# Middle phase of the preact conv kernel: ring of 21 tiles, product and squares folded into the pool sums, double-buffered norm weights and bias

A Trainium2 kernel in raw Bass, reviewed for correctness before it was run.

## The reference

~~~python
import numpy as np
import jax
import jax.numpy as jnp
def _softmax(x, axis=-1):
    return jax.nn.softmax(x, axis=axis)
def _gelu(x):
    return jax.nn.gelu(x, approximate=True)
def _silu(x):
    return jax.nn.silu(x)
def _sigmoid(x):
    return jax.nn.sigmoid(x)
def _layernorm(x, axis=-1, eps=1e-5):
    m = jnp.mean(x, axis=axis, keepdims=True)
    v = jnp.var(x, axis=axis, keepdims=True)
    return (x - m) / jnp.sqrt(v + eps)
def _scatter_add(tgt, idx, src, axis=0):
    return tgt.at[idx].add(src)
def _segment_sum(src, seg, n):
    return jax.ops.segment_sum(src, seg, n)
kernel_name = 'mk_conv_preact_d2_conv_nchw128_3c73a5'
def setup_inputs(seed: int = 0):
    np.random.seed(seed)
    _w = jnp.asarray
    def _rec_inputs():
        import jax
        import jax.numpy as jnp
        _gk = jax.random.key(seed)
        x = -7.109e-05 + 0.9999 * jax.random.normal(jax.random.fold_in(_gk, 1), (8, 128, 256, 256), jnp.float32)
        return x
    x = _rec_inputs()
    def _L0_conv_setup():
        import jax, jax.numpy as jnp
        import numpy as np
        B, C, H, W, O = (8, 128, 256, 256, 128)
        key = jax.random.key(seed)
        k1, k2, k3, k4 = jax.random.split(key, 4)
        x = jax.random.normal(k1, (B, C, H, W), dtype=jnp.float32)
        theta_s = jax.random.uniform(k2, (C, 2), dtype=jnp.float32, minval=-1.0, maxval=1.0)
        w_dw = jax.random.normal(k3, (C,), dtype=jnp.float32) * 0.1
        w_pw = jax.random.normal(k4, (O, C), dtype=jnp.float32) * (1.0 / np.sqrt(C))
        return {'x': x, 'theta_s': theta_s, 'w_dw': w_dw, 'w_pw': w_pw}
    _L0_conv_all = _L0_conv_setup()
    _L0_conv_in = {k: v for k, v in _L0_conv_all.items() if k in ('theta_s', 'w_dw', 'w_pw', )}
    del _L0_conv_all
    def _L1_conv_setup():
        import jax, jax.numpy as jnp
        import numpy as np
        from jax import lax
        EPS = 1e-05
        def haar_dwt(x):
            B, C, H, W = x.shape
            xr = x.reshape(B, C, H // 2, 2, W // 2, 2)
            x00 = xr[:, :, :, 0, :, 0]
            x01 = xr[:, :, :, 0, :, 1]
            x10 = xr[:, :, :, 1, :, 0]
            x11 = xr[:, :, :, 1, :, 1]
            ll = (x00 + x01 + x10 + x11) * 0.5
            lh = (x00 + x01 - x10 - x11) * 0.5
            hl = (x00 - x01 + x10 - x11) * 0.5
            hh = (x00 - x01 - x10 + x11) * 0.5
            return (ll, lh, hl, hh)
        def haar_idwt(ll, lh, hl, hh):
            y00 = (ll + lh + hl + hh) * 0.5
            y01 = (ll + lh - hl - hh) * 0.5
            y10 = (ll - lh + hl - hh) * 0.5
            y11 = (ll - lh - hl + hh) * 0.5
            B, C, H, W = ll.shape
            top = jnp.stack([y00, y01], axis=-1)
            bot = jnp.stack([y10, y11], axis=-1)
            y = jnp.stack([top, bot], axis=3)
            return y.reshape(B, C, 2 * H, 2 * W)
        def conv1x1(x, w, b):
            return jnp.einsum('bchw,oc->bohw', x, w) + b[None, :, None, None]
        def batchnorm(x, g, b):
            mu = jnp.mean(x, axis=(0, 2, 3), keepdims=True)
            var = jnp.var(x, axis=(0, 2, 3), keepdims=True)
            xh = (x - mu) * lax.rsqrt(var + EPS)
            return xh * g[None, :, None, None] + b[None, :, None, None]
        def layernorm_chw(x, g, b):
            mu = jnp.mean(x, axis=(1, 2, 3), keepdims=True)
            var = jnp.var(x, axis=(1, 2, 3), keepdims=True)
            xh = (x - mu) * lax.rsqrt(var + EPS)
            return xh * g[None, :, None, None] + b[None, :, None, None]
        def dwconv3x3(x, w, b):
            C = x.shape[1]
            y = lax.conv_general_dilated(x, w, (1, 1), [(1, 1), (1, 1)], dimension_numbers=('NCHW', 'OIHW', 'NCHW'), feature_group_count=C)
            return y + b[None, :, None, None]
        gelu = lambda x: jax.nn.gelu(x, approximate=False)
        key = jax.random.key(seed)
        ks = jax.random.split(key, 16)
        C = 128
        B, H, W = (8, 256, 256)
        f = jnp.float32
        s = lambda k, shape, fan: jax.random.normal(k, shape, f) * (1.0 / np.sqrt(fan))
        return {'x': jax.random.normal(ks[0], (B, C, H, W), f), 'w_c1': s(ks[1], (C, 4 * C), 4 * C), 'b_c1': jnp.zeros((C,), f), 'bn1_g': jnp.ones((C,), f), 'bn1_b': jnp.zeros((C,), f), 'dw_w': s(ks[2], (C, 1, 3, 3), 9), 'dw_b': jnp.zeros((C,), f), 'gn_g': jnp.ones((C,), f), 'gn_b': jnp.zeros((C,), f), 'pw1_w': s(ks[3], (C, C), C), 'pw1_b': jnp.zeros((C,), f), 'pw2_w': s(ks[4], (C, C), C), 'pw2_b': jnp.zeros((C,), f), 'w_c2': s(ks[5], (4 * C, C), C), 'b_c2': jnp.zeros((4 * C,), f), 'bn2_g': jnp.ones((4 * C,), f), 'bn2_b': jnp.zeros((4 * C,), f)}
    _L1_conv_all = _L1_conv_setup()
    _L1_conv_in = {k: v for k, v in _L1_conv_all.items() if k in ('w_c1', 'b_c1', 'bn1_g', 'bn1_b', 'dw_w', 'dw_b', 'gn_g', 'gn_b', 'pw1_w', 'pw1_b', 'pw2_w', 'pw2_b', 'w_c2', 'b_c2', 'bn2_g', 'bn2_b', )}
    del _L1_conv_all
    return {
        "x": x,
        "L0_conv_theta_s": _L0_conv_in["theta_s"],
        "L0_conv_w_dw": _L0_conv_in["w_dw"],
        "L0_conv_w_pw": _L0_conv_in["w_pw"],
        "L1_conv_w_c1": _L1_conv_in["w_c1"],
        "L1_conv_b_c1": _L1_conv_in["b_c1"],
        "L1_conv_bn1_g": _L1_conv_in["bn1_g"],
        "L1_conv_bn1_b": _L1_conv_in["bn1_b"],
        "L1_conv_dw_w": _L1_conv_in["dw_w"],
        "L1_conv_dw_b": _L1_conv_in["dw_b"],
        "L1_conv_gn_g": _L1_conv_in["gn_g"],
        "L1_conv_gn_b": _L1_conv_in["gn_b"],
        "L1_conv_pw1_w": _L1_conv_in["pw1_w"],
        "L1_conv_pw1_b": _L1_conv_in["pw1_b"],
        "L1_conv_pw2_w": _L1_conv_in["pw2_w"],
        "L1_conv_pw2_b": _L1_conv_in["pw2_b"],
        "L1_conv_w_c2": _L1_conv_in["w_c2"],
        "L1_conv_b_c2": _L1_conv_in["b_c2"],
        "L1_conv_bn2_g": _L1_conv_in["bn2_g"],
        "L1_conv_bn2_b": _L1_conv_in["bn2_b"],
    }
def reference(x, L0_conv_theta_s, L0_conv_w_dw, L0_conv_w_pw, L1_conv_w_c1, L1_conv_b_c1, L1_conv_bn1_g, L1_conv_bn1_b, L1_conv_dw_w, L1_conv_dw_b, L1_conv_gn_g, L1_conv_gn_b, L1_conv_pw1_w, L1_conv_pw1_b, L1_conv_pw2_w, L1_conv_pw2_b, L1_conv_w_c2, L1_conv_b_c2, L1_conv_bn2_g, L1_conv_bn2_b):
    import jax
    import jax.numpy as jnp
    def _L0_conv_ref(x, theta_s, w_dw, w_pw):
        import jax, jax.numpy as jnp
        import numpy as np
        B, C, H, W, O = (8, 128, 256, 256, 128)
        b, c, h, w = x.shape
        xp = jnp.pad(x, ((0, 0), (0, 0), (1, 1), (1, 1)))
        hp, wp = (h + 2, w + 2)
        t = -theta_s
        ft = jnp.floor(t)
        dt = t - ft
        ft = ft.astype(jnp.int32)
        m = jnp.arange(1, h + 1)
        n = jnp.arange(1, w + 1)
        y0 = jnp.clip(m[None, :] + ft[:, 0:1], 0, hp - 1)
        y1 = jnp.clip(m[None, :] + ft[:, 0:1] + 1, 0, hp - 1)
        x0 = jnp.clip(n[None, :] + ft[:, 1:2], 0, wp - 1)
        x1 = jnp.clip(n[None, :] + ft[:, 1:2] + 1, 0, wp - 1)
        cidx = jnp.arange(c)[:, None, None]
        z1 = xp[:, cidx, y0[:, :, None], x0[:, None, :]]
        z2 = xp[:, cidx, y0[:, :, None], x1[:, None, :]]
        z3 = xp[:, cidx, y1[:, :, None], x0[:, None, :]]
        z4 = xp[:, cidx, y1[:, :, None], x1[:, None, :]]
        dy = dt[:, 0][None, :, None, None]
        dx = dt[:, 1][None, :, None, None]
        s = z1 * (1 - dy) * (1 - dx) + z2 * (1 - dy) * dx + z3 * dy * (1 - dx) + z4 * dy * dx
        s = s * w_dw[None, :, None, None]
        return jnp.einsum('bchw,oc->bohw', s, w_pw)
    def _L1_conv_ref(x, w_c1, b_c1, bn1_g, bn1_b, dw_w, dw_b, gn_g, gn_b, pw1_w, pw1_b, pw2_w, pw2_b, w_c2, b_c2, bn2_g, bn2_b):
        import jax, jax.numpy as jnp
        import numpy as np
        from jax import lax
        EPS = 1e-05
        def haar_dwt(x):
            B, C, H, W = x.shape
            xr = x.reshape(B, C, H // 2, 2, W // 2, 2)
            x00 = xr[:, :, :, 0, :, 0]
            x01 = xr[:, :, :, 0, :, 1]
            x10 = xr[:, :, :, 1, :, 0]
            x11 = xr[:, :, :, 1, :, 1]
            ll = (x00 + x01 + x10 + x11) * 0.5
            lh = (x00 + x01 - x10 - x11) * 0.5
            hl = (x00 - x01 + x10 - x11) * 0.5
            hh = (x00 - x01 - x10 + x11) * 0.5
            return (ll, lh, hl, hh)
        def haar_idwt(ll, lh, hl, hh):
            y00 = (ll + lh + hl + hh) * 0.5
            y01 = (ll + lh - hl - hh) * 0.5
            y10 = (ll - lh + hl - hh) * 0.5
            y11 = (ll - lh - hl + hh) * 0.5
            B, C, H, W = ll.shape
            top = jnp.stack([y00, y01], axis=-1)
            bot = jnp.stack([y10, y11], axis=-1)
            y = jnp.stack([top, bot], axis=3)
            return y.reshape(B, C, 2 * H, 2 * W)
        def conv1x1(x, w, b):
            return jnp.einsum('bchw,oc->bohw', x, w) + b[None, :, None, None]
        def batchnorm(x, g, b):
            mu = jnp.mean(x, axis=(0, 2, 3), keepdims=True)
            var = jnp.var(x, axis=(0, 2, 3), keepdims=True)
            xh = (x - mu) * lax.rsqrt(var + EPS)
            return xh * g[None, :, None, None] + b[None, :, None, None]
        def layernorm_chw(x, g, b):
            mu = jnp.mean(x, axis=(1, 2, 3), keepdims=True)
            var = jnp.var(x, axis=(1, 2, 3), keepdims=True)
            xh = (x - mu) * lax.rsqrt(var + EPS)
            return xh * g[None, :, None, None] + b[None, :, None, None]
        def dwconv3x3(x, w, b):
            C = x.shape[1]
            y = lax.conv_general_dilated(x, w, (1, 1), [(1, 1), (1, 1)], dimension_numbers=('NCHW', 'OIHW', 'NCHW'), feature_group_count=C)
            return y + b[None, :, None, None]
        gelu = lambda x: jax.nn.gelu(x, approximate=False)
        ll, lh, hl, hh = haar_dwt(x)
        h = jnp.concatenate([ll, lh, hl, hh], axis=1)
        h = gelu(batchnorm(conv1x1(h, w_c1, b_c1), bn1_g, bn1_b))
        res = h
        o = dwconv3x3(h, dw_w, dw_b)
        o = layernorm_chw(o, gn_g, gn_b)
        o = conv1x1(o, pw1_w, pw1_b)
        o = gelu(o)
        o = conv1x1(o, pw2_w, pw2_b)
        h = o + res
        h = gelu(batchnorm(conv1x1(h, w_c2, b_c2), bn2_g, bn2_b))
        C = h.shape[1] // 4
        return haar_idwt(h[:, :C], h[:, C:2 * C], h[:, 2 * C:3 * C], h[:, 3 * C:])
    def _gn(v, G=32, eps=1e-5):
        B_, C_, H_, W_ = v.shape
        g = v.reshape(B_, G, C_ // G, H_, W_)
        m = jnp.mean(g, axis=(2, 3, 4), keepdims=True)
        s = jnp.var(g, axis=(2, 3, 4), keepdims=True)
        return ((g - m) / jnp.sqrt(s + eps)).reshape(v.shape)
    def _ln_c(v, eps=1e-6):
        m = jnp.mean(v, axis=1, keepdims=True)
        s = jnp.var(v, axis=1, keepdims=True)
        return (v - m) / jnp.sqrt(s + eps)
    def _ln_t(v, eps=1e-5):
        m = jnp.mean(v, axis=-1, keepdims=True)
        s = jnp.var(v, axis=-1, keepdims=True)
        return (v - m) / jnp.sqrt(s + eps)
    def _to_tokens(v):
        B_, C_, H_, W_ = v.shape
        return v.reshape(B_, C_, H_ * W_).transpose(0, 2, 1)
    def _from_tokens(t, like):
        B_, C_, H_, W_ = like.shape
        return t.transpose(0, 2, 1).reshape(B_, C_, H_, W_)
    x = x + _L0_conv_ref(_gn(x), L0_conv_theta_s, L0_conv_w_dw, L0_conv_w_pw)
    x = x + _L1_conv_ref(_gn(x), L1_conv_w_c1, L1_conv_b_c1, L1_conv_bn1_g, L1_conv_bn1_b, L1_conv_dw_w, L1_conv_dw_b, L1_conv_gn_g, L1_conv_gn_b, L1_conv_pw1_w, L1_conv_pw1_b, L1_conv_pw2_w, L1_conv_pw2_b, L1_conv_w_c2, L1_conv_b_c2, L1_conv_bn2_g, L1_conv_bn2_b)
    return x
_drawn_inputs = setup_inputs
def setup_inputs(seed=0):
    import zlib
    import numpy as np
    out = dict(_drawn_inputs(seed))
    spreads = {'L1_conv_b_c1': (0.0, 0.8),
     'L1_conv_bn1_g': (1.0, 0.2),
     'L1_conv_bn1_b': (0.0, 0.1),
     'L1_conv_dw_b': (0.0, 0.1),
     'L1_conv_gn_g': (1.0, 0.2),
     'L1_conv_gn_b': (0.0, 0.302),
     'L1_conv_pw1_b': (0.0, 0.1),
     'L1_conv_pw2_b': (0.0, 0.8),
     'L1_conv_b_c2': (0.0, 0.8),
     'L1_conv_bn2_g': (1.0, 0.2),
     'L1_conv_bn2_b': (0.0, 0.1)}
    factors = {}
    for name, (base, spread) in spreads.items():
        noise = np.random.default_rng([zlib.crc32(name.encode()), seed]).standard_normal(out[name].shape)
        drawn = base * np.exp(spread * noise) if base else spread * noise
        out[name] = jnp.asarray(drawn.astype(out[name].dtype))
    for name, factor in factors.items():
        out[name] = (out[name] * factor).astype(out[name].dtype)
    return out
~~~

## The kernel before

This version passed the check below.

Parts that the change does not touch are left out, as marked.

~~~python
import itertools
from contextlib import ExitStack
import concourse.bass as bass
from concourse import mybir
F32 = mybir.dt.float32
BF16 = mybir.dt.bfloat16
ALU = mybir.AluOpType
ACT = mybir.ActivationFunctionType
P = 128
B, H, W = 8, 256, 256
HH, HW = H // 2, W // 2
G = 4
BANK = 512
ROWS = 8
CH = ROWS * W
NCH = H // ROWS
SLOTS = 4
NG = NCH // SLOTS
HELD = 6
ARENA = 51200
HC = CH // 4
TROWS = 8
TILE = TROWS * HW
NT = HH // TROWS
ACT_TAP = (1, 1)
POOL_TAPS = [(1, 0), (1, 2), (0, 0)]
PE_TAP = (0, 1)
PE_ROWS = 6
DVE_TAPS = [(0, 2), (0, 1), (2, 0), (2, 1), (2, 2)]
EARLY = 3
HEAD = 18
HEAD_PE_TAPS = [(0, 0), (0, 1), (0, 2)]
TILES = B * NT
RING = 20
OLD_LAG = RING - 1
TAIL = TILES - NT
DVE_PIECES = 3
EPS = 1e-5
TINY = 2.0 ** -30
LEAD = 8
assert HC == BANK and NCH % SLOTS == 0 and TILE == 2 * BANK
def preact_kernel(nc, x, theta_s, w_dw, w_pwT, w_c1T, b_c1, bn1_g, bn1_b, dw_w, dw_b, gn_g, gn_b,
                  pw1_wT, pw1_b, pw2_wT, pw2_b, w_c2T, b_c2, bn2_g, bn2_b, out):
    y1_dram = nc.dram_tensor("y1_dram", (B * NT, P, TILE), F32, kind="Internal").ap()
    h2_dram = nc.dram_tensor("h2_dram", (B * NT, P, TILE), F32, kind="Internal").ap()
    with ExitStack() as ctx:
        def sb(name, shape, dt=F32):
            return ctx.enter_context(nc.sbuf_tensor(name, shape, dt))
        def sem(name):
            return ctx.enter_context(nc.semaphore(name))
        ident = sb("ident", [P, P])
        group_mean = sb("group_mean", [P, P])
        all_mean = sb("all_mean", [P, P])
        ones = sb("ones", [P, ROWS])
        theta = sb("theta", [P, 2])
        wdw = sb("wdw", [P, 1])
        bc1 = sb("bc1", [P, 1])
        bn1 = sb("bn1", [P, 2])
        taps = sb("taps", [P, 9])
        tap_diag = sb("tap_diag", [P, len(HEAD_PE_TAPS), P])
        bdw = sb("bdw", [P, 1])
        gn = sb("gn", [P, 2])
        pw1T = sb("pw1T", [P, P])
        bpw1 = sb("bpw1", [P, 1])
        pw2T = sb("pw2T", [P, P])
        bpw2 = sb("bpw2", [P, 1])
        c2T = sb("c2T", [P, 4, P])
        bc2 = sb("bc2", [P, 4])
        bn2 = sb("bn2", [P, 2, 4])
        shift = sb("shift", [P, 8])
        center_y, center_x = shift[:, 0:1], shift[:, 1:2]
        up, left = shift[:, 2:3], shift[:, 3:4]
        down, right = shift[:, 4:5], shift[:, 5:6]
        center_w, inv_center_y = shift[:, 6:7], shift[:, 7:8]
        small = sb("small", [P, 40])
        mom = small[:, 0:2]
        gmom = small[:, 2:4]
        gmom_x = small[:, 38:40]
        var, std, rstd, tmp = (small[:, k:k + 1] for k in range(4, 8))
        scale0, scale0r, q0, bias0 = (small[:, k:k + 1] for k in range(8, 12))
        pad_u = small[:, 12:13]
        q1, bias1, h_scale, h_bias = (small[:, k:k + 1] for k in range(13, 17))
        ln_scale, ln_shift, bias_pw1, h2_mean = (small[:, k:k + 1] for k in range(17, 21))
        z_mean, z_scale, z_bias = small[:, 21:25], small[:, 25:29], small[:, 29:33]
        pad_x = small[:, 37:38]
        z_tmp, z_std = small[:, 33:37], sb("z_std", [P, 4])
        part = sb("part", [P, 2])
        sums_o = sb("sums_o", [P, 2, NT])
        warm = sb("warm", [P, 1])
        gram = sb("gram", [P, P + 1])
        arena = sb("arena", [P, ARENA])
        at = [0]
        def cut(n):
            at[0] += n
            assert at[0] <= ARENA
            return arena[:, at[0] - n:at[0]]
        def four(block):
            return block.rearrange("p (q n) -> p q n", q=4)
        ring = cut((SLOTS * ROWS + 2) * W).rearrange("p (r c) -> p r c", c=W)
        u_buf = [cut(ROWS * (W + 2)).rearrange("p (r c) -> p r c", c=W + 2) for _ in range(2)]
        v_buf = [cut(CH) for _ in range(2)]
# ... lines 102 to 104 left out
        x1_more = [cut(CH) for _ in range(HELD - SLOTS)]
        squares = cut(CH // 2).bitcast(BF16)
        y1_squares = squares[:, 0:BANK]
        y1_out = [cut(TILE) for _ in range(2)]
        pwT, w_center, w_right = (cut(P) for _ in range(3))
        c1H, w_c1b = (four(cut(4 * P)) for _ in range(2))
        c1T_ll = cut(P)
        bands, c1T = (four(x1_buf[0][:, k * (4 * P):(k + 1) * (4 * P)]) for k in range(2))
        stats_x = cut(NCH * DVE_PIECES * 6)
        sums_x = cut(2 * NCH).rearrange("p (a n) -> p a n", a=2)
        sums_x1 = cut(3 * NCH).rearrange("p (a n) -> p a n", a=3)
        sums_first = cut(3 * SLOTS).rearrange("p (a n) -> p a n", a=3)
        at[0] = 0
        h_rows = cut((RING * TROWS + 2) * (HW + 2)).rearrange("p (r c) -> p r c", c=HW + 2)
        o_ring = [cut(TILE) for _ in range(RING)]
        y1_in = [cut(TILE) for _ in range(2)]
        a_buf = cut(TILE)
        hT_buf = [cut(4 * (P + 1)).rearrange("p (k c) -> p k c", k=4) for _ in range(2)]
        o_squares = cut(TILE // 2).bitcast(BF16)
        pool_a, pool_b = (cut(TILE) for _ in range(2))
        w_pw1b = cut(P)
        pool_sum = [cut(TILE) for _ in range(2)]
        at[0] = 0
        h2_in = [cut(TILE) for _ in range(2)]
        g_buf = [cut(4 * HC).rearrange("p (q n) -> p q n", q=4) for _ in range(2)]
        s_buf = [cut(4 * HC).rearrange("p (n r a c) -> p n r a c", n=2, a=2, c=HW) for _ in range(2)]
        y_buf = [cut(CH) for _ in range(SLOTS)]
        cov_w = four(cut(4 * P))
        h2_mean_row = cut(2 * P)[0:1, :].rearrange("p (a n) -> p a n", a=2)
        ps = ctx.enter_context(nc.psum_tensor("ps", [P, 8, BANK], F32))
        sums_y1 = ps[:, 6, :].rearrange("p (a n) -> p a n", a=2)
        ps_small = ps[:, 7, :]
        ps_small_x = ps[:, 7, 8:16]
        ps_small_o = ps[:, 3, 400:408]
        def z_bank(q):
            k = 4 * int(q > TAIL and (q - TAIL) % 2 == 1)
            return ps[:, k:k + 2, :]
        ps_gram = ps[:, 3, 0:P + 1]
        def dw_base(t):
            return (4, 6, 0)[t % 3] if t < HEAD else 4 + 2 * (t % 2)
        def dw_before(t):
            return next((k for k in range(t - 1, -1, -1) if dw_base(k) == dw_base(t)), None)
        def dw(t):
            return ps[:, dw_base(t):dw_base(t) + 2, :].rearrange("p a (r c) -> p (a r) c", c=HW)
        def flat(block):
            return block.rearrange("p r c -> p (r c)")
        def rows(block):
            return block.rearrange("p (r c) -> p r c", c=HW)
        def top(t, dy=1):
            return 1 if dy == 0 and t % NT == 0 else 0
        def end(t, dy=1):
            return TROWS - 1 if dy == 2 and t % NT == NT - 1 else TROWS
        def h_tile(t, dy=1, dx=1, first=0, last=TROWS):
            r = 1 + t % RING * TROWS + dy - 1
            return h_rows[:, r + max(first, top(t, dy)):r + min(last, end(t, dy)), dx:dx + HW]
        def pe_taps(t):
            return [(tap, half) for tap in HEAD_PE_TAPS for half in range(2)] if t < HEAD else [(PE_TAP, half) for half in range(2)]
        def pool_taps(t):
            return POOL_TAPS[:2] if t < HEAD else POOL_TAPS
        def pool_ops(t):
            return 2 * len(pool_taps(t)) - 2
        def pool_done(t):
            return sum(pool_ops(k) for k in range(t + 1))
        def dve_taps(t):
            if t < HEAD:
                return [(tap, 0) for tap in DVE_TAPS if tap not in HEAD_PE_TAPS]
            return [(tap, PE_ROWS if tap == PE_TAP else 0) for tap in DVE_TAPS]
        def early(t):
            return 2 if t < HEAD else EARLY
        def tap_weight(dy, dx):
            return taps[:, 3 * dy + dx:3 * dy + dx + 1]
        def tap_order(s):
            late = [(s - 2, i) for i in range(early(s - 2), len(dve_taps(s - 2)) + 1)]
            soon = [(s - 1, i) for i in range(early(s - 1))]
            pairs = itertools.zip_longest(late, soon)
            return [op for pair in pairs for op in pair if op and 0 <= op[0] < TILES]
        TAP_COUNT = {}
        for s_ in range(TILES + 2):
            for t_, i_ in tap_order(s_):
                TAP_COUNT[t_, i_] = len(TAP_COUNT) + 1
        def o_made(t):
            return TAP_COUNT[t, len(dve_taps(t))]
        def norm_step(s):
            return (s - NT - 2) // NT if s >= NT + 2 and (s - 2) % NT == 0 and s < TILES + NT else None
        def banks(half):
            return ps[:, 2 * half:2 * half + 2, :].rearrange("p a n -> p (a n)")
# ... lines 191 to 242 left out
        CONSTS = 7
        PARAMS = [(theta[:, :], theta_s), (wdw[:, :], w_dw), (c1T[:, :, :], w_c1T), (taps[:, :], dw_w),
                  (c2T[:, :, :], w_c2T), (pwT, w_pwT)]
        LATE_PARAMS = [(bc1[:, :], b_c1), (bn1[:, 0:1], bn1_g), (bn1[:, 1:2], bn1_b), (bdw[:, :], dw_b),
# ... lines 247 to 255 left out
        def _(sp):
# ... lines 257 to 367 left out
            for s in range(TILES + OLD_LAG):
# ... lines 369 to 372 left out
                if 0 <= q < TAIL:
                    sp.wait_ge(h2_ready, nth(q))
                    if q >= 4:
                        sp.wait_ge(h2_stored[q % 4], 16 * (q // 4))
                    sp.dma_start(h2_dram[q], o_ring[q % RING]).then_inc(h2_stored[q % 4], 16)
            for k in range(4):
                sp.wait_ge(h2_stored[k], 4 * TAIL)
# ... lines 380 to 391 left out
        def _(pool):
# ... lines 393 to 419 left out
                with pool.Fori(1, NG - 1) as g:
                    copy_top(b, g)
                    copy_bottom(b, g)
                copy_top(b, NG - 1)
            image_rows(0)
            with pool.Fori(1, B) as b:
                image_rows(b)
            def pool_tap(out, t, tap):
                dy, dx = tap
                pool.tensor_scalar(rows(out)[:, top(t, dy):end(t, dy), :], h_tile(t, dy, dx), tap_weight(dy, dx), 0.0,
                                   ALU.mult, ALU.add).then_inc(pool_step, 1)
            for t in range(TILES):
                n = pool_done(t - 1)
                pool.wait_ge(h_ready, nth(t))
                if t:
                    pool.wait_ge(pool_step, n)
                pool_tap(pool_a, t, POOL_TAPS[0])
                pool.wait_ge(product_made, t + 1)
                if t >= 2:
                    pool.wait_ge(dw_acc, o_made(t - 2))
                pool.wait_ge(pool_step, n + 1)
                pool.tensor_tensor(pool_sum[t % 2], pool_a, pool_b, ALU.add).then_inc(pool_step, 1)
                if len(pool_taps(t)) > 2:
                    pool.wait_ge(pool_step, n + 2)
                    pool_tap(pool_a, t, POOL_TAPS[2])
                    pool.wait_ge(pool_step, n + 3)
                    first, last = top(t, POOL_TAPS[2][0]) * HW, end(t, POOL_TAPS[2][0]) * HW
                    total = pool_sum[t % 2][:, first:last]
                    pool.tensor_tensor(total, total, pool_a[:, first:last], ALU.add).then_inc(pool_step, 1)
            def store_image(b, n):
                with pool.Fori(0, NG) as g:
                    for s in range(SLOTS):
                        pool.wait_ge(y_ready, n * NCH + g * SLOTS + (s + 1))
                        pool.dma_start(out[b, :, bass.ds((g * SLOTS + s) * CH, CH)], y_buf[s],
                                       accum_op=ALU.add).then_inc(out_stored[s], 16)
            store_image(B - 1, 0)
            with pool.Fori(0, B - 1) as b:
                store_image(b, b + 1)
        @block.scalar
        def _(act):
            for stored in x1_stored + y1_stored:
                act.sem_inc(stored, 16)
            for counter in (x_summed, x_added, x_in_psum, x1_ready, sq_done, y1_ready, y1_counted, h_ready, dw_put,
                            a_ready, hT_ready, o_squared, g_ready):
                act.sem_inc(counter, LEAD)
            def square_root(n):
                act.wait_ge(var_ready, n)
                nc.scalar.activation(std, var, ACT.Sqrt).then_inc(std_ready, 1)
            def put_x(b, g, s, half):
# ... lines 469 to 472 left out
                nc.scalar.activation(banks(half), ring[:, bass.ds(1 + s * ROWS + half * 4, 4), :]
                                     .rearrange("p r c -> p (r c)"), ACT.Copy).then_inc(x_in_psum, 1)
            def put_next(b, g, s, half, last):
                if s < SLOTS - 1:
# ... lines 477 to 483 left out
            def take_x1(b, g, s, half, place):
# ... lines 485 to 499 left out
                nc.scalar.activation(x1_made(s, place)[:, half * (CH // 2):(half + 1) * (CH // 2)], banks(half),
                                     ACT.Identity, bias=bias0, accum_out=total).then_inc(x1_ready, 1)
            def store_x1(b, g, s, place):
                i = g * SLOTS + s
                act.wait_ge(x1_ready, nth((b * NCH + i) * 2 + 1))
                act.dma_start(out[b, :, bass.ds(i * CH, CH)], x1_made(s, place)).then_inc(x1_stored[s], 16)
            def square_x1(b, g, s, place, c):
# ... lines 507 to 511 left out
                total = sums_first[:, 2, s:s + 1] if place == "first" else sums_x1[:, 2, bass.ds(i, 1)]
                nc.scalar.activation(squares, x1_made(s, place), ACT.Square, accum_out=total).then_inc(sq_done, 1)
            def sum_x(b, g, s):
                q = b * NCH + g * SLOTS + s
# ... lines 516 to 626 left out
            def make_h(t):
                p = t % RING
                if t >= RING:
                    act.wait_ge(h2_ready, nth(t - RING))
                act.wait_ge(y1_loaded[t % 2], 16 * (t // 2) + 16)
                y1 = rows(y1_in[t % 2])
                if p == 0 and t % NT:
                    nc.scalar.activation(h_rows[:, RING * TROWS + 1, 1:HW + 1], y1[:, 0, :], ACT.Gelu,
                                         bias=h_bias, scale=h_scale)
                if p == RING - 1 and t % NT != NT - 1:
                    nc.scalar.activation(h_rows[:, 0, 1:HW + 1], y1[:, TROWS - 1, :], ACT.Gelu,
                                         bias=h_bias, scale=h_scale)
                nc.scalar.activation(h_tile(t), y1, ACT.Gelu, bias=h_bias, scale=h_scale).then_inc(h_ready, 1)
            def make_a(q):
                act.wait_ge(pw1_done, nth(q))
                if q % NT == 0:
                    act.wait_ge(ln_ready, q // NT + 1)
                if q:
                    act.wait_ge(pw2_done, nth(q - 1))
                nc.scalar.activation(a_buf, z_bank(q).rearrange("p a n -> p (a n)"), ACT.Gelu,
                                     bias=bias_pw1).then_inc(a_ready, 1)
            def copy_hT(q, half):
                n = q * 2 + half
                act.wait_ge(hT_done, nth(n))
                if q:
                    act.wait_ge(gram_done, nth(n - 2))
                nc.scalar.activation(hT_buf[half][:, :, 0:P], ps[:, 2, :].rearrange("p (k c) -> p k c", k=4),
                                     ACT.Copy).then_inc(hT_ready, 1)
            def put_tap(t):
                act.wait_ge(h_ready, nth(t))
                if t == 0:
                    act.wait_ge(primed, 2)
                if dw_before(t) is not None:
                    act.wait_ge(dw_acc, o_made(dw_before(t)))
                nc.scalar.activation(dw(t), h_tile(t, *ACT_TAP), ACT.Copy,
                                     scale=tap_weight(*ACT_TAP)).then_inc(dw_put, 1)
            def make_product(t):
                if t:
                    act.wait_ge(pool_step, pool_done(t - 2) + 2)
                nc.scalar.activation(rows(pool_b), h_tile(t, *POOL_TAPS[1]), ACT.Copy,
                                     scale=tap_weight(*POOL_TAPS[1])).then_inc(product_made, 1)
            def square_o(t):
                m = t % NT
                act.wait_ge(dw_acc, o_made(t))
                if m == 0 and t:
                    act.wait_ge(mom_ready, 2 * B + t // NT)
                if t:
                    act.wait_ge(o_squared, nth(t - 1))
                nc.scalar.activation(o_squares, o_ring[t % RING], ACT.Square,
                                     accum_out=sums_o[:, 1, m:m + 1]).then_inc(o_squared, 1)
            def warm_gelu(n):
                act.wait_ge(warmed, n)
                nc.scalar.activation(warm[:, :], ones[:, 0:1], ACT.Gelu).then_inc(warmed, 1)
            warm_gelu(0)
            for s in range(TILES + OLD_LAG + 1):
                q = s - OLD_LAG
                if s < TILES:
                    make_h(s)
                if 0 <= s - 1 < TILES:
                    make_product(s - 1)
                if 0 <= q < TILES:
                    make_a(q)
                if 0 <= s - 3 < TILES and (s - 3) % NT != NT - 1:
                    square_o(s - 3)
                if q >= 1:
                    copy_hT(q - 1, 0)
                b = norm_step(s)
                if b is not None:
                    square_root(b + (2 * B + 2))
                    warm_gelu(b + 1)
                if s < TILES:
                    put_tap(s)
                if q >= 1:
                    copy_hT(q - 1, 1)
                if 0 <= s - 2 < TILES and (s - 2) % NT == NT - 1:
                    square_o(s - 2)
            act.wait_ge(var_ready, 3 * B + 2)
            nc.scalar.activation(z_std[:, :], z_tmp, ACT.Sqrt).then_inc(std_ready, 1)
            warm_gelu(B + 1)
            act.wait_ge(bn2_ready, 1)
            def gelu_z(t, k):
                act.wait_ge(c2_done, nth(t))
                act.wait_ge(s_done, nth(t, 2))
                for q in range(4):
                    last = nc.scalar.activation(g_buf[k][:, q, :], ps[:, 4 * k + q, :], ACT.Gelu,
                                                bias=z_bias[:, q:q + 1], scale=z_scale[:, q:q + 1])
                last.then_inc(g_ready, 1)
            def halve(t, s):
                act.wait_ge(y_added, t + 1)
                nc.scalar.activation(y_buf[s], y_buf[s], ACT.Copy, scale=0.5).then_inc(y_ready, 1)
            gelu_z(0, 0)
            gelu_z(1, 1)
            for s in range(2, SLOTS):
# ... lines 720 to 728 left out
        def _(pe):
            mm = nc.tensor.matmul
            for counter in (conv_done, c1_done, pw1_done, pw2_done, hT_done, gram_done, c2_done):
                pe.sem_inc(counter, LEAD)
            def channel_means(n, weights, ps_small=ps_small):
                pe.wait_ge(mom_ready, n)
                mm(ps_small[:, 0:2], weights[:, :], mom, start=True, stop=True).then_inc(gmom_ready, 1)
            def vector_product(n, weights, vec, ps_small=ps_small):
                pe.wait_ge(vec_ready, n)
                mm(ps_small[:, 4:5], weights, vec, start=True, stop=True).then_inc(vec_done, 1)
            def conv(b, g, s):
                t = b * NCH + g * SLOTS + s
                k = s % 2
                for half in range(2):
# ... lines 743 to 745 left out
                    for r in range(2 * half, 2 * half + 2) if not three_in_v(b, s) else ():
                        mm(ps[:, r, :], w_right[:, :], u_buf[k][:, 2 * r:2 * r + 2, 2:W + 2],
                           start=False, stop=False, skip_group_check=True)
                    if half == 0:
                        pe.wait_ge(v_done, t + 1)
                    for r in range(2 * half, 2 * half + 2):
                        last = mm(ps[:, r, :], w_center[:, :], v_buf[k][:, r * BANK:(r + 1) * BANK],
                                  start=False, stop=True, skip_group_check=True)
                    last.then_inc(conv_done, 1)
# ... lines 755 to 772 left out
            def prime(bank):
                return mm(ps[:, bank, :], ident[:, :], c2T[:, :, :], start=True, stop=True)
            def shift_group(b, g, before, tail, place):
                first, last = place == "first", place == "last"
# ... lines 777 to 817 left out
            pe.wait_ge(c1_ready, B)
            for s in range(SLOTS):
                c1(B - 1, 0, s)
            for s in range(SLOTS):
                c1(B - 1, 1, s)
            with pe.Fori(2, NG) as g:
                for s in range(SLOTS):
                    c1(B - 1, g, s)
            def first_conv(q):
                if q % NT == 0:
                    pe.wait_ge(w_ready, q // NT + 1)
                if q == 0:
                    pe.wait_ge(dw_acc, o_made(HEAD - 1))
                elif q == TAIL + 1:
                    pe.wait_ge(dw_acc, o_made(TILES - 1))
                else:
                    pe.wait_ge(h2_ready, nth(q - 2 if q > TAIL else q - 1))
                for half in range(2):
                    last = mm(z_bank(q)[:, half, :], w_pw1b[:, :], o_ring[q % RING][:, half * BANK:(half + 1) * BANK],
                              start=True, stop=True)
                last.then_inc(pw1_done, 1)
            def second_conv(q):
                pe.wait_ge(a_ready, nth(q))
                for half in range(2):
                    last = mm(z_bank(q)[:, half, :], pw2T[:, :], a_buf[:, half * BANK:(half + 1) * BANK],
                              start=True, stop=True)
                last.then_inc(pw2_done, 1)
            def turn_h2(q, half):
                n = q * 2 + half
                pe.wait_ge(h2_ready, nth(q))
                if n:
                    pe.wait_ge(hT_ready, nth(n - 1))
                for c in range(4):
                    at_ = half * BANK + c * P
                    last = nc.tensor.transpose(ps[:, 2, c * P:(c + 1) * P],
                                               o_ring[q % RING][:, at_:at_ + P], ident[:, :])
                last.then_inc(hT_done, 1)
            def gram_half(q, half):
# ... lines 856 to 859 left out
                for c in range(4):
                    last = mm(ps_gram, hT_buf[half][:, c, 0:P], hT_buf[half][:, c, :],
                              start=(m == 0 and half == 0 and c == 0),
                              stop=(m == NT - 1 and half == 1 and c == 3), skip_group_check=True)
                last.then_inc(gram_done, 1)
            def norm_product(n, weights, vec, counter, out, made):
                pe.wait_ge(counter, n)
                mm(out, weights[:, :], vec, start=False, stop=True, skip_group_check=True).then_inc(made, 1)
            def add_pe_taps(t):
                pe.wait_ge(dw_put, nth(t))
                for tap, half in pe_taps(t):
                    bottom = min(4, (TROWS if t < HEAD else PE_ROWS) - 4 * half)
                    rows_ = h_tile(t, *tap, 4 * half, 4 * half + bottom)
                    first = max(0, top(t, tap[0]) - 4 * half) * HW
                    last = mm(ps[:, dw_base(t) + half, first:bottom * HW], tap_diag[:, HEAD_PE_TAPS.index(tap), :], rows_,
                              start=False, stop=True, skip_group_check=True)
                last.then_inc(pe_tapped, 1)
# ... lines 877 to 879 left out
            last.then_inc(primed, 1)
            for s in range(TILES + OLD_LAG + 2):
                q = s - OLD_LAG
                b, after = norm_step(s), norm_step(s - 1)
                if after is not None:
                    norm_product(after + (2 * B + 1), pw1T, ln_shift, vec_ready, ps_small_o[:, 4:5], vec_done)
                if 0 <= q <= TAIL:
                    first_conv(q)
                if TAIL <= q < TILES - 1:
                    first_conv(q + 1)
                if b is not None:
                    norm_product(b + (2 * B + 1), all_mean, mom, mom_ready, ps_small_o[:, 0:2], gmom_ready)
                if 1 <= q <= TILES:
                    turn_h2(q - 1, 0)
                if q >= 2 and b is None and after is None:
                    gram_half(q - 2, 1)
                if 0 <= q < TILES:
                    second_conv(q)
                if q >= 2 and not (b is None and after is None):
                    pe.wait_ge(var_ready, b + (2 * B + 2)) if after is None else pe.wait_ge(ln_ready, after + 1)
                    gram_half(q - 2, 1)
                if 1 <= q <= TILES:
# ... lines 902 to 905 left out
            pe.wait_ge(cov_ready, 1)
            mm(ps[0:1, 0, 0:P], h2_mean, ident[:, :], start=True, stop=True).then_inc(cov_done, 1)
            pe.wait_ge(cov_ready, 2)
            mm(ps[:, 1, 0:P], h2_mean_row[:, 0, :], h2_mean_row[:, 1, :], start=True, stop=True).then_inc(cov_done, 1)
            pe.wait_ge(cov_ready, 3)
            mm(ps[:, 2, :], gram[:, 0:P], c2T[:, :, :], start=True, stop=True)
# ... lines 912 to 932 left out
        def _(dve):
# ... lines 934 to 949 left out
            def root(n):
                ts(var, tmp, EPS, None, ALU.add).then_inc(var_ready, 1)
                dve.wait_ge(std_ready, n)
                refine(rstd, std, var)
# ... lines 954 to 985 left out
            SETUP_STEPS = 23
# ... lines 987 to 1013 left out
            def group_variance(n, gm, ps_means):
# ... lines 1015 to 1018 left out
                done(ts(tmp, tmp, 0.0, -1.0, ALU.min, ALU.mult))
                ts(var, tmp, EPS, None, ALU.add).then_inc(var_ready, 1)
            def group_root(n):
                dve.wait_ge(std_ready, n)
# ... lines 1023 to 1031 left out
            def x_weights():
                ts(w_center[:, :], pwT[:, :], scale0, None, ALU.mult)
                ts(w_right[:, :], pwT[:, :], scale0r, None, ALU.mult).then_inc(shift_ready, 1)
            def x_bias(n):
                dve.wait_ge(vec_done, n)
                ts(bias0, ps_small_x[:, 4:5], -1.0, None, ALU.mult).then_inc(bias0_ready, 1)
            def keep_first(b):
                dve.wait_ge(sq_done, nth(b * NCH + (SLOTS - 1)))
                done(nc.vector.tensor_copy(sums_x1[:, :, 0:SLOTS], sums_first[:, :, :]))
            def x1_moments(b):
# ... lines 1042 to 1045 left out
                done(nc.vector.tensor_reduce(mom[:, 1:2], sums_x1[:, 2, :], mybir.AxisListType.X, ALU.add))
                ts(mom, mom, 1.0 / (H * W), None, ALU.mult).then_inc(mom_ready, 1)
            def x1_scales(n):
                group_root(n)
# ... lines 1050 to 1142 left out
            IMAGE_STEPS = 27
# ... lines 1144 to 1161 left out
            done(nc.vector.tensor_reduce(part[:, :], sums_y1[:, :, :], mybir.AxisListType.X, ALU.add))
            done(ts(mom, part[:, :], 1.0 / (B * HH * HW), None, ALU.mult))
            done(stt(out=tmp, in0=mom[:, 0:1], scalar=mom[:, 0:1], in1=mom[:, 1:2],
                     op0=ALU.mult, op1=ALU.subtract))
            done(ts(tmp, tmp, 0.0, -1.0, ALU.min, ALU.mult))
            root(2 * B + 1)
            done(tt(h_scale, bn1[:, 0:1], rstd, ALU.mult))
# ... lines 1169 to 1178 left out
            MIDDLE = steps[0] + steps[1]
            def make_h2(q):
                dve.wait_ge(pw2_done, nth(q))
                stt(out=rows(o_ring[q % RING]), in0=z_bank(q).rearrange("p a (r c) -> p (a r) c", c=HW),
                    scalar=bpw2[:, :], in1=h_tile(q), op0=ALU.add, op1=ALU.add).then_inc(h2_ready, 1)
            def add_tap(t, i):
                (dy, dx), first = dve_taps(t)[i]
                if i == 0:
                    dve.wait_ge(pe_tapped, t + 1)
                else:
                    dve.wait_ge(dw_acc, TAP_COUNT[t, i - 1])
                if dy == 2 and t % NT != NT - 1:
                    dve.wait_ge(h_ready, nth(t + 1))
                acc = dw(t)[:, max(first, top(t, dy)):end(t, dy), :]
                stt(out=acc, in0=h_tile(t, dy, dx, first), scalar=tap_weight(dy, dx), in1=acc,
                    op0=ALU.mult, op1=ALU.add).then_inc(dw_acc, 1)
            def finish_o(t):
                dve.wait_ge(dw_acc, TAP_COUNT[t, len(dve_taps(t)) - 1])
                dve.wait_ge(pool_step, pool_done(t))
                if t >= RING:
                    q = t - RING
                    dve.wait_ge(h2_stored[q % 4], 16 * (q // 4) + 16)
                    dve.wait_ge(hT_done, nth(q * 2 + 1))
                stt(out=o_ring[t % RING], in0=flat(dw(t)), scalar=1.0, in1=pool_sum[t % 2], op0=ALU.mult, op1=ALU.add,
                    accum_out=sums_o[:, 0, t % NT:t % NT + 1]).then_inc(dw_acc, 1)
            def add_gram(b):
                dve.wait_ge(gram_done, nth((b + 1) * (2 * NT) - 1))
                if b:
                    dve.wait_ge(gram_added, b)
                tt(gram[:, :], gram[:, :], ps_gram, ALU.add).then_inc(gram_added, 1)
            def o_moments(b):
                if b:
                    dve.wait_ge(gram_done, nth((b * NT - 3) * 2))
                nc.vector.memset(ps_small_o, 0.0)
                dve.wait_ge(dw_acc, o_made((b + 1) * NT - 1))
                dve.wait_ge(o_squared, nth((b + 1) * NT - 1))
                done(nc.vector.tensor_reduce(mom, sums_o[:, :, :], mybir.AxisListType.X, ALU.add))
                done(ts(mom, mom, 1.0 / (HH * HW), None, ALU.mult))
                done(stt(out=tmp, in0=mom[:, 0:1], scalar=mom[:, 0:1], in1=mom[:, 1:2],
                         op0=ALU.mult, op1=ALU.subtract))
                done(tt(mom[:, 0:1], mom[:, 0:1], bdw[:, :], ALU.add))
                stt(out=mom[:, 1:2], in0=mom[:, 0:1], scalar=mom[:, 0:1], in1=tmp,
                    op0=ALU.mult, op1=ALU.subtract).then_inc(mom_ready, 1)
            def o_weights(b):
                group_root(b + (2 * B + 2))
                done(tt(ln_scale, rstd, gn[:, 0:1], ALU.mult))
                dve.wait_ge(pw1_done, nth(b * NT - 1))
                ts(w_pw1b[:, :], pw1T[:, :], ln_scale, None, ALU.mult).then_inc(w_ready, 1)
                done(stt(out=ln_shift, in0=bdw[:, :], scalar=gmom[:, 0:1], in1=ln_scale,
                         op0=ALU.subtract, op1=ALU.mult))
                tt(ln_shift, ln_shift, gn[:, 1:2], ALU.add).then_inc(vec_ready, 1)
            def o_bias(b):
                dve.wait_ge(vec_done, b + (2 * B + 1))
                dve.wait_ge(a_ready, nth(b * NT - 1))
                tt(bias_pw1, ps_small_o[:, 4:5], bpw1[:, :], ALU.add).then_inc(ln_ready, 1)
            start_steps(MIDDLE)
            for s in range(TILES + OLD_LAG + 2):
                q = s - OLD_LAG
                b = norm_step(s)
                after = norm_step(s - 1)
                gram_end = q >= NT + 1 and (q - 1) % NT == 0
                if b is not None:
                    o_moments(b)
                for n, (t, i) in enumerate(tap_order(s)):
                    if i == len(dve_taps(t)):
                        finish_o(t)
                    else:
                        add_tap(t, i)
                    if n == 0 and after is not None:
                        o_bias(after)
                    if n == 3 and gram_end:
                        add_gram((q - 1) // NT - 1)
                    if n == 1 and b is not None:
                        group_variance(b + (2 * B + 1), gmom, ps_small_o)
                if s >= TILES + 2:
                    if after is not None:
                        o_bias(after)
                    if b is not None:
                        group_variance(b + (2 * B + 1), gmom, ps_small_o)
                if 0 <= q < TILES:
                    make_h2(q)
                if b is not None:
                    o_weights(b)
                if gram_end and s >= TILES + 2:
                    add_gram((q - 1) // NT - 1)
            count = float(B * HH * HW)
            dve.wait_ge(gram_added, B)
            ts(h2_mean, gram[:, P:P + 1], 1.0 / count, None, ALU.mult).then_inc(cov_ready, 1)
            dve.wait_ge(cov_done, 1)
            ts(h2_mean_row[:, 0, :], ps[0:1, 0, 0:P], -1.0, None, ALU.mult)
            nc.vector.tensor_copy(h2_mean_row[:, 1, :], ps[0:1, 0, 0:P]).then_inc(cov_ready, 1)
            dve.wait_ge(cov_done, 2)
# ... lines 1271 to 1276 left out
            dve.wait_ge(cov_done, 4)
            ts(z_tmp, ps[:, 4, 0:4], 0.0, EPS, ALU.max, ALU.add).then_inc(var_ready, 1)
            dve.wait_ge(std_ready, 3 * B + 2)
            refine(z_scale, z_std[:, :], z_tmp)
# ... lines 1281 to 1305 left out
def kernel(**inputs):
# ... lines 1307 to 1338 left out
    for name, a in laid.items():
        a = np.ascontiguousarray(a)
        feed["in_" + name] = a
        args[name] = nc.dram_tensor("in_" + name, a.shape, mybir.dt.from_np(a.dtype), kind="ExternalInput").ap()
    args["out"] = nc.dram_tensor("out_x", (B, P, H * W), F32, kind="ExternalOutput").ap()
# ... lines 1344 to 1347 left out
~~~

## The change

The middle phase gets one more tile of lag: `RING` goes to 21 and `HEAD` to 19, so each image's normalisation has an extra step before its first pointwise conv needs the result. Most of the space comes from dropping `pool_b` and `o_squares`. ACT writes its tap product straight into `pool_sum[t % 2]`, Pool adds in place, and the squares of `o` land in the same buffer once `finish_o` has read it. `w_pw1b` and `bias_pw1` are doubled by image parity, so DVE can prepare the next image's weights and bias while PE and ACT still use the current ones.

~~~diff
--- before.py
+++ after.py
@@ -16,9 +16,9 @@
 NCH = H // ROWS
 SLOTS = 4
 NG = NCH // SLOTS
 HELD = 6
-ARENA = 51200
+ARENA = 51300
 HC = CH // 4
 TROWS = 8
 TILE = TROWS * HW
 NT = HH // TROWS
@@ -27,12 +27,12 @@
 PE_TAP = (0, 1)
 PE_ROWS = 6
 DVE_TAPS = [(0, 2), (0, 1), (2, 0), (2, 1), (2, 2)]
 EARLY = 3
-HEAD = 18
+HEAD = 19
 HEAD_PE_TAPS = [(0, 0), (0, 1), (0, 2)]
 TILES = B * NT
-RING = 20
+RING = 21
 OLD_LAG = RING - 1
 TAIL = TILES - NT
 DVE_PIECES = 3
 EPS = 1e-5
@@ -71,17 +71,18 @@
         center_y, center_x = shift[:, 0:1], shift[:, 1:2]
         up, left = shift[:, 2:3], shift[:, 3:4]
         down, right = shift[:, 4:5], shift[:, 5:6]
         center_w, inv_center_y = shift[:, 6:7], shift[:, 7:8]
-        small = sb("small", [P, 40])
+        small = sb("small", [P, 42])
         mom = small[:, 0:2]
         gmom = small[:, 2:4]
         gmom_x = small[:, 38:40]
         var, std, rstd, tmp = (small[:, k:k + 1] for k in range(4, 8))
         scale0, scale0r, q0, bias0 = (small[:, k:k + 1] for k in range(8, 12))
         pad_u = small[:, 12:13]
         q1, bias1, h_scale, h_bias = (small[:, k:k + 1] for k in range(13, 17))
-        ln_scale, ln_shift, bias_pw1, h2_mean = (small[:, k:k + 1] for k in range(17, 21))
+        ln_scale, ln_shift, _, h2_mean = (small[:, k:k + 1] for k in range(17, 21))
+        bias_pw1 = [small[:, k:k + 1] for k in range(40, 42)]
         z_mean, z_scale, z_bias = small[:, 21:25], small[:, 25:29], small[:, 29:33]
         pad_x = small[:, 37:38]
         z_tmp, z_std = small[:, 33:37], sb("z_std", [P, 4])
         part = sb("part", [P, 2])
@@ -119,11 +120,10 @@
         o_ring = [cut(TILE) for _ in range(RING)]
         y1_in = [cut(TILE) for _ in range(2)]
         a_buf = cut(TILE)
         hT_buf = [cut(4 * (P + 1)).rearrange("p (k c) -> p k c", k=4) for _ in range(2)]
-        o_squares = cut(TILE // 2).bitcast(BF16)
-        pool_a, pool_b = (cut(TILE) for _ in range(2))
-        w_pw1b = cut(P)
+        pool_a = cut(TILE)
+        w_pw1b = [cut(P) for _ in range(2)]
         pool_sum = [cut(TILE) for _ in range(2)]
         at[0] = 0
         h2_in = [cut(TILE) for _ in range(2)]
         g_buf = [cut(4 * HC).rearrange("p (q n) -> p q n", q=4) for _ in range(2)]
@@ -434,12 +434,10 @@
                 if t:
                     pool.wait_ge(pool_step, n)
                 pool_tap(pool_a, t, POOL_TAPS[0])
                 pool.wait_ge(product_made, t + 1)
-                if t >= 2:
-                    pool.wait_ge(dw_acc, o_made(t - 2))
                 pool.wait_ge(pool_step, n + 1)
-                pool.tensor_tensor(pool_sum[t % 2], pool_a, pool_b, ALU.add).then_inc(pool_step, 1)
+                pool.tensor_tensor(pool_sum[t % 2], pool_a, pool_sum[t % 2], ALU.add).then_inc(pool_step, 1)
                 if len(pool_taps(t)) > 2:
                     pool.wait_ge(pool_step, n + 2)
                     pool_tap(pool_a, t, POOL_TAPS[2])
                     pool.wait_ge(pool_step, n + 3)
@@ -643,9 +641,9 @@
                     act.wait_ge(ln_ready, q // NT + 1)
                 if q:
                     act.wait_ge(pw2_done, nth(q - 1))
                 nc.scalar.activation(a_buf, z_bank(q).rearrange("p a n -> p (a n)"), ACT.Gelu,
-                                     bias=bias_pw1).then_inc(a_ready, 1)
+                                     bias=bias_pw1[q // NT % 2]).then_inc(a_ready, 1)
             def copy_hT(q, half):
                 n = q * 2 + half
                 act.wait_ge(hT_done, nth(n))
                 if q:
@@ -660,20 +658,20 @@
                     act.wait_ge(dw_acc, o_made(dw_before(t)))
                 nc.scalar.activation(dw(t), h_tile(t, *ACT_TAP), ACT.Copy,
                                      scale=tap_weight(*ACT_TAP)).then_inc(dw_put, 1)
             def make_product(t):
-                if t:
-                    act.wait_ge(pool_step, pool_done(t - 2) + 2)
-                nc.scalar.activation(rows(pool_b), h_tile(t, *POOL_TAPS[1]), ACT.Copy,
+                if t >= 2:
+                    act.wait_ge(o_squared, nth(t - 2))
+                nc.scalar.activation(rows(pool_sum[t % 2]), h_tile(t, *POOL_TAPS[1]), ACT.Copy,
                                      scale=tap_weight(*POOL_TAPS[1])).then_inc(product_made, 1)
             def square_o(t):
                 m = t % NT
                 act.wait_ge(dw_acc, o_made(t))
                 if m == 0 and t:
                     act.wait_ge(mom_ready, 2 * B + t // NT)
                 if t:
                     act.wait_ge(o_squared, nth(t - 1))
-                nc.scalar.activation(o_squares, o_ring[t % RING], ACT.Square,
+                nc.scalar.activation(pool_sum[t % 2], o_ring[t % RING], ACT.Square,
                                      accum_out=sums_o[:, 1, m:m + 1]).then_inc(o_squared, 1)
             def warm_gelu(n):
                 act.wait_ge(warmed, n)
                 nc.scalar.activation(warm[:, :], ones[:, 0:1], ACT.Gelu).then_inc(warmed, 1)
@@ -685,10 +683,8 @@
                 if 0 <= s - 1 < TILES:
                     make_product(s - 1)
                 if 0 <= q < TILES:
                     make_a(q)
-                if 0 <= s - 3 < TILES and (s - 3) % NT != NT - 1:
-                    square_o(s - 3)
                 if q >= 1:
                     copy_hT(q - 1, 0)
                 b = norm_step(s)
                 if b is not None:
@@ -697,9 +693,9 @@
                 if s < TILES:
                     put_tap(s)
                 if q >= 1:
                     copy_hT(q - 1, 1)
-                if 0 <= s - 2 < TILES and (s - 2) % NT == NT - 1:
+                if 0 <= s - 2 < TILES:
                     square_o(s - 2)
             act.wait_ge(var_ready, 3 * B + 2)
             nc.scalar.activation(z_std[:, :], z_tmp, ACT.Sqrt).then_inc(std_ready, 1)
             warm_gelu(B + 1)
@@ -832,9 +828,9 @@
                     pe.wait_ge(dw_acc, o_made(TILES - 1))
                 else:
                     pe.wait_ge(h2_ready, nth(q - 2 if q > TAIL else q - 1))
                 for half in range(2):
-                    last = mm(z_bank(q)[:, half, :], w_pw1b[:, :], o_ring[q % RING][:, half * BANK:(half + 1) * BANK],
+                    last = mm(z_bank(q)[:, half, :], w_pw1b[q // NT % 2], o_ring[q % RING][:, half * BANK:(half + 1) * BANK],
                               start=True, stop=True)
                 last.then_inc(pw1_done, 1)
             def second_conv(q):
                 pe.wait_ge(a_ready, nth(q))
@@ -1221,17 +1217,19 @@
                     op0=ALU.mult, op1=ALU.subtract).then_inc(mom_ready, 1)
             def o_weights(b):
                 group_root(b + (2 * B + 2))
                 done(tt(ln_scale, rstd, gn[:, 0:1], ALU.mult))
-                dve.wait_ge(pw1_done, nth(b * NT - 1))
-                ts(w_pw1b[:, :], pw1T[:, :], ln_scale, None, ALU.mult).then_inc(w_ready, 1)
+                if b:
+                    dve.wait_ge(pw1_done, nth((b - 1) * NT - 1))
+                ts(w_pw1b[b % 2], pw1T[:, :], ln_scale, None, ALU.mult).then_inc(w_ready, 1)
                 done(stt(out=ln_shift, in0=bdw[:, :], scalar=gmom[:, 0:1], in1=ln_scale,
                          op0=ALU.subtract, op1=ALU.mult))
                 tt(ln_shift, ln_shift, gn[:, 1:2], ALU.add).then_inc(vec_ready, 1)
             def o_bias(b):
                 dve.wait_ge(vec_done, b + (2 * B + 1))
-                dve.wait_ge(a_ready, nth(b * NT - 1))
-                tt(bias_pw1, ps_small_o[:, 4:5], bpw1[:, :], ALU.add).then_inc(ln_ready, 1)
+                if b:
+                    dve.wait_ge(a_ready, nth((b - 1) * NT - 1))
+                tt(bias_pw1[b % 2], ps_small_o[:, 4:5], bpw1[:, :], ALU.add).then_inc(ln_ready, 1)
             start_steps(MIDDLE)
             for s in range(TILES + OLD_LAG + 2):
                 q = s - OLD_LAG
                 b = norm_step(s)
~~~

## The check

The check is the build for the chip, then a run in the instruction-level simulator with its race detector on. The run must end, and the outputs must be finite and agree with the reference within bounds. The ways it can end:

A. it passes
B. a data race: two accesses to the same memory (SBUF, PSUM or DRAM) that nothing orders, a PSUM bank conflict among them
C. a semaphore race: a wait that different increments can meet, or an increment or clear that is not ordered with a wait and can change what the wait sees
D. deadlock or hang: instructions wait on each other for ever, whether the build finds the cycle, the simulator stops, or the run times out
E. NaN or inf turns up in an output or on the way
F. wrong values: finite, but they differ from the reference by more than the check allows
G. a read of memory that was never written or still holds another tile's data, or an access out of bounds
H. the build refuses the kernel: no space, an operand or instruction that the hardware rules do not allow, or a check of the builder such as low-precision accumulation
I. the chip stops the program with an error

## The review, before the run

**Least trusted: the step alignment between `norm_step` and the gram pipeline.**

`norm_step(s)` depends only on `NT`: image b is normalised at s = 16b + 18. The gram work follows `q = s - OLD_LAG`, and `OLD_LAG` moves from 19 to 20. `o_moments(b)` keeps its first wait, `dve.wait_ge(gram_done, nth((b * NT - 3) * 2))`. That wait protects bank 3, which `ps_gram` shares with `ps_small_o`.

Take b = 1, s = 34. The wait is for gram index 26, which is tile 13, half 0.

- Before: q = 15. PE's previous step had q = 14 and ended with tile 13, half 0. The wait named exactly the newest gram issued, so it could be met.
- After: q = 14. PE's previous step (s = 33, q = 13) issued `gram_half(11, 1)` and then tile 12, half 0. Those are indices 23 and 24, so two increments are missing.

The missing ones are PE work of s = 34 itself. In that step PE first runs `first_conv(14)`. Then comes `norm_product(b + (2 * B + 1), all_mean, mom, mom_ready, ...)`, which waits for `mom_ready` 18. Only the end of `o_moments(1)` gives that increment. `turn_h2(q - 1, 0)`, the transpose of tile 13, comes after that wait in PE order. The gram of tile 13 needs this transpose, whatever the omitted lines hold.

So DVE waits for gram 26 before it makes the moments, and PE waits for the moments before it can reach gram 26. No other instruction shown increments `gram_done` or `mom_ready` at this point. For b = 0 the wait is skipped by `if b:`, so the first image gets through.

The wait is exact elsewhere too: `add_gram` uses `nth((b + 1) * (2 * NT) - 1)` for the last of an image's 32 halves. `nth` therefore has no slack that could hide two missing increments.

**Checked and found safe**

- `pool_sum[t % 2]`: `make_product(t)` waits for `o_squared` of t-2, Pool waits `product_made, t + 1`, `finish_o` waits `pool_done(t)`, and `square_o(t)` waits `o_made(t)`. The removed Pool wait on `dw_acc` is covered transitively.
- `square_o` at step s: `finish_o(s-2)` runs in the same DVE step and needs no ACT work later than `make_h(s)`, which comes before `square_o(s-2)` in ACT's order, so no cycle. `sums_o` column 0 is protected by the `mom_ready` wait.
- `w_pw1b[b % 2]`: the last reader is tile 16(b-1)-1, and `pw1_done, nth((b - 1) * NT - 1)` waits for it. Readers wait for `w_ready`.
- `bias_pw1[b % 2]`: the same pattern with `a_ready` and `ln_ready`. Columns 40 and 41 exist in the widened `small`.
- `HEAD = 19`: tile 18 uses bank 4 and tile 17 is the last on bank 0. `first_conv(0)` waits for `o_made(18)`, finished at s = 20. `dw_before` follows the bases.
- `o_ring` reuse: `finish_o(t)` waits for the store and for `hT_done` of t-21, issued by PE step t. The halo rows use `RING` consistently.

**Space**

The middle layout is 22100 + 21504 + 2048 + 1024 + 1032 + 1024 + 256 + 2048 = 51036 floats, under 51300. The arena and the visible tensors total about 212.4 kB. The Trainium skill's page "SBUF — State Buffer" gives about 208 KiB usable. It fits with 32-byte padding, but closely; coarser padding would be refused.

**Residual doubt**

Arena offsets moved, so `y1_in` lies over different first-phase buffers, and the loads that order this are in omitted lines. The squares change from bf16 to fp32 output, which does no harm to the sums.

A: 3%, B: 3%, C: 1%, D: 88%, E: 0.5%, F: 1%, G: 0.5%, H: 2.5%, I: 0.5%

Forecast: D.

## The result

The version deadlocked.

~~~text
DeadlockException: Deadlock detected!
simulate(): machine quiescent with 10 timeline(s) still parked — deadlock:
  core 0 I-11488: parked on SemWait { wait: SyncWait { sync_type: semaphore, id: 172, ant_name: Some("hT_done"), wait_mode: sem_ge_imm, wait_value: Some(35), wait_reg: None }, receive_overhead_ns: 4 }
  core 0 I-15884: parked on DeviceAcquire { device: Engine { engine: PE, component: WAIT_STAGE }, role: OTHER, parts: DeviceParts { mask: 65535, mode: 0 } }
  core 0 I-15884: parked on SemWait { wait: SyncWait { sync_type: semaphore, id: 107, ant_name: Some("mom_ready"), wait_mode: sem_ge_imm, wait_value: Some(18), wait_reg: None }, receive_overhead_ns: 29 }
  core 0 I-15886: parked on DeviceAcquire { device: Engine { engine: PE, component: WAIT_STAGE }, role: OTHER, parts: DeviceParts { mask: 65535, mode: 0 } }
  core 0 I-22382: parked on SemWait { wait: SyncWait { sync_type: semaphore, id: 174, ant_name: Some("gram_done"), wait_mode: sem_ge_imm, wait_value: Some(35), wait_reg: None }, receive_overhead_ns: 7 }
  core 0 I-22384: parked on DeviceAcquire { device: Engine { engine: DVE, component: WAIT_STAGE }, role: OTHER, parts: DeviceParts { mask: 65535, mode: 0 } }
  core 0 I-2836: parked on SemWait { wait: SyncWait { sync_type: semaphore, id: 171, ant_name: Some("h2_ready"), wait_mode: sem_ge_imm, wait_value: Some(23), wait_reg: None }, receive_overhead_ns: 0 }
  core 0 I-3728: parked on SemWait { wait: SyncWait { sync_type: semaphore, id: 166, ant_name: Some("product_made"), wait_mode: sem_ge_imm, wait_value: Some(35), wait_reg: None }, receive_overhead_ns: 8 }
  Core 0: DVE waits for PE, PE waits for DVE.
  The program has branches, so an instruction said to be still to come may never run.
  Core 0: DVE is stuck at I-22382 (Memset, kernel.py:1208): gram_done (Sem174) is 33 and must be >= 35. PE I-15899 (Matmult, kernel.py:857) would add 1, but comes 12 instructions after I-15884, where PE is stuck; 230 more instructions would add to it.
  Core 0: PE is stuck at I-15884 (Matmult, kernel.py:863): mom_ready (Sem107) is 17 and must be >= 18. DVE I-22393 (TensorScalarPtr, kernel.py:1216) would add 1, but comes 6 instructions after I-22382, where DVE is stuck; 6 more instructions would add to it.
  Core 0: SP is stuck at I-2836 (EventSemaphore, just before kernel.py:377): h2_ready (Sem171) is 22 and must be >= 23. DVE I-22421 (TensorScalarPtr, kernel.py:1178) would add 1, but comes 22 instructions after I-22382, where DVE is stuck; 113 more instructions would add to it.
[cut]
~~~

## The repair

A later version passed the same check. Against the failing version:

~~~diff
--- before.py
+++ after.py
@@ -1198,19 +1198,19 @@
                 stt(out=o_ring[t % RING], in0=flat(dw(t)), scalar=1.0, in1=pool_sum[t % 2], op0=ALU.mult, op1=ALU.add,
                     accum_out=sums_o[:, 0, t % NT:t % NT + 1]).then_inc(dw_acc, 1)
             def add_gram(b):
                 dve.wait_ge(gram_done, nth((b + 1) * (2 * NT) - 1))
                 if b:
                     dve.wait_ge(gram_added, b)
                 tt(gram[:, :], gram[:, :], ps_gram, ALU.add).then_inc(gram_added, 1)
             def o_moments(b):
                 if b:
-                    dve.wait_ge(gram_done, nth((b * NT - 3) * 2))
+                    dve.wait_ge(gram_done, nth((b * NT + (NT + 2 - OLD_LAG - 2)) * 2))
                 nc.vector.memset(ps_small_o, 0.0)
                 dve.wait_ge(dw_acc, o_made((b + 1) * NT - 1))
                 dve.wait_ge(o_squared, nth((b + 1) * NT - 1))
                 done(nc.vector.tensor_reduce(mom, sums_o[:, :, :], mybir.AxisListType.X, ALU.add))
                 done(ts(mom, mom, 1.0 / (HH * HW), None, ALU.mult))
                 done(stt(out=tmp, in0=mom[:, 0:1], scalar=mom[:, 0:1], in1=mom[:, 1:2],
                          op0=ALU.mult, op1=ALU.subtract))
                 done(tt(mom[:, 0:1], mom[:, 0:1], bdw[:, :], ALU.add))
                 stt(out=mom[:, 1:2], in0=mom[:, 0:1], scalar=mom[:, 0:1], in1=tmp,
~~~

## Why

**The cause.** `RING = 21` makes `OLD_LAG = RING - 1` equal to 20, where it was 19. One unchanged line still carries the old lag as a bare 3. In `o_moments`, `dve.wait_ge(gram_done, nth((b * NT - 3) * 2))` holds back the memset of `ps_small_o` until the gram matmuls are out of bank 3, which `ps_gram` shares.

**The arithmetic.** `norm_step(s)` does not depend on the lag: image b is normalised at s = 16b + 18, so b = 1 falls at s = 34. Gram work follows `q = s - OLD_LAG`. With lag 19 that step has q = 15, and with lag 20 it has q = 14.

For b = 1 the wait names index (16 - 3) * 2 = 26, which is tile 13, half 0. The tool prints the value as 35, which fits 26 + 1 + `LEAD`. The count stands at 33, so indices 0 to 24 are done and the newest is tile 12, half 0. Indices 25 and 26 are missing.

**Code order.**
- On DVE, the memset with the `gram_done` wait comes first in `o_moments(1)`. The `stt` that raises `mom_ready` comes later in the same function. The tool places it 6 instructions after I-22382.
- On PE, `norm_product(b + (2 * B + 1), all_mean, mom, mom_ready, ...)` waits for `mom_ready` 18. `turn_h2(q - 1, 0)` and `gram_half(q - 2, 1)` follow it in step 34. The next `gram_done` increment comes 12 instructions after I-15884.

DVE therefore waits for grams that lie behind PE's wait, and PE waits for moments that lie behind DVE's wait. `mom_ready` is 17 and needs 18.

**The other parked waits are consequences.**
- `hT_done` 35 is index 26, the transpose of tile 13 behind PE's wait, which `copy_hT(13, 0)` on ACT needs.
- `h2_ready` 23 is tile 14, which `make_h2(14)` produces later in DVE's step 34.
- `product_made` 35 is Pool's wait at t = 34. ACT makes that product at s = 35, after the step it is stuck in.

Image 0 passes because the wait is under `if b:`.

**The repair.** The only changed line replaces the constant with `NT + 2 - OLD_LAG - 2`. For lag 19 this gives -3, the old number. For lag 20 it gives -4, so b = 1 waits for index 24, value 33, which was already reached.

This cures the fault and keeps the protection. At the norm step q = NT * (b + 1) + 2 - `OLD_LAG`, and tile q - 2, half 0 is the newest gram issued before PE's `norm_product`. All later grams stand behind that `mom_ready` wait in PE order, so the memset cannot meet one. `gram_half(q - 2, 1)` then waits for `var_ready`, or for `ln_ready` in the step after, before it writes the bank again.

The other parts of the change are the same in the repaired version, which passed, so they are not faults under this check: the in-place pool sums, the doubled `w_pw1b` and `bias_pw1`, `HEAD`, and the arena size.

**Not settled.** The bodies of `nth` and of the last PE lines of the step are left out. Their behaviour is inferred from the printed values 33 and 35, which fit. Whether lags other than 19 and 20 work with the new formula was not run.

## On a chip

The same program would hang on a chip: DVE runs its instructions in order, PE keeps its matmuls in program order (only weight loads may be pulled ahead), and the cycle follows from code order and does not depend on timing. This rests on the code and on the Trainium skill's pages "TensorE: Matmul & The Clock Gate" for the order and "Debugging Trainium Hangs", which names an unsatisfiable set of semaphore waits as a cause of hangs; it was not run on a chip.

## The review in hindsight

The review named the cause and the letter. The deciding step was to work out q for the first image whose wait is live, under both lags: "After: q = 14", and from it "two increments are missing". The run shows exactly that, with `gram_done` at 33 against 35. The review then placed PE's `mom_ready` wait ahead of the transpose and grams in the same step. That turned a late wait into a cycle, and the tool names the same two instructions as the blockers.

It also saw that `if b:` lets image 0 through. The places it called safe are unchanged in the version that passed, and the kernel fitted in SBUF as it expected, since the build reached simulation.

One argument was weaker than it sounds. That `nth` has no slack was inferred from its use in `add_gram`, while the body of `nth` is left out. The printed wait value of 35 for index 26 now supports it.

## What to carry to other kernels

When a pipeline lag or ring depth changes, search the unchanged lines for waits whose index carries the old lag as a bare number, and write them in terms of the lag constant. For each such wait, compute the step, the newest increment the other engine has issued by then, and the index demanded, for the first trip on which the wait is live. If the missing increment stands behind that engine's own wait for something the waiter makes only after its wait, and nothing else supplies either, the two deadlock, even though the same line was exact with the old lag.
